# Attention output projection takes the GpSimd and Vector partial sums separately, with the matching semaphore changes in the PV stage

A Trainium2 kernel in raw Bass, reviewed for correctness before it was run.

## The reference

~~~python
import numpy as np
import jax
import jax.numpy as jnp
def _softmax(x, axis=-1):
    return jax.nn.softmax(x, axis=axis)
def _gelu(x):
    return jax.nn.gelu(x, approximate=True)
def _silu(x):
    return jax.nn.silu(x)
def _sigmoid(x):
    return jax.nn.sigmoid(x)
def _layernorm(x, axis=-1, eps=1e-05):
    m = jnp.mean(x, axis=axis, keepdims=True)
    v = jnp.var(x, axis=axis, keepdims=True)
    return (x - m) / jnp.sqrt(v + eps)
def _scatter_add(tgt, idx, src, axis=0):
    return tgt.at[idx].add(src)
def _segment_sum(src, seg, n):
    return jax.ops.segment_sum(src, seg, n)
kernel_name = 'mk_adaln_d1_jaxref_r4_8d4f0b'
def setup_inputs(seed: int=0):
    np.random.seed(seed)
    _w = jnp.asarray
    def _L0_attn_setup():
        import jax, jax.numpy as jnp
        import numpy as np
        import math
        B, L, D, H = (2, 512, 256, 16)
        def _log_sparse_mask(L):
            m = np.zeros((L, L), dtype=bool)
            for i in range(L):
                for k in range(int(math.log2(i + 1)) + 1):
                    j = i - 2 ** k
                    if j >= 0:
                        m[i, j] = True
                m[i, i] = True
            return m
        key = jax.random.key(seed)
        ks = jax.random.split(key, 9)
        s = 0.02
        return {'x': jax.random.normal(ks[0], (B, L, D), dtype=jnp.float32), 'Wq': jax.random.normal(ks[1], (D, D), dtype=jnp.float32) * s, 'bq': jnp.zeros((D,), dtype=jnp.float32), 'Wk': jax.random.normal(ks[2], (D, D), dtype=jnp.float32) * s, 'bk': jnp.zeros((D,), dtype=jnp.float32), 'Wv': jax.random.normal(ks[3], (D, D), dtype=jnp.float32) * s, 'bv': jnp.zeros((D,), dtype=jnp.float32), 'Wo': jax.random.normal(ks[4], (D, D), dtype=jnp.float32) * s, 'bo': jnp.zeros((D,), dtype=jnp.float32)}
    _L0_attn_in = _L0_attn_setup()
    def _L0_ffn_setup():
        import jax, jax.numpy as jnp
        import numpy as np
        BLOCK_SIZE = 32
        FP6_E2M3_MAX = 7.5
        def _build_fp6_e2m3_grid():
            vals = set()
            for bits in range(64):
                s = bits >> 5 & 1
                e = bits >> 3 & 3
                m = bits & 7
                v = m / 8.0 if e == 0 else (1.0 + m / 8.0) * 2.0 ** (e - 1)
                vals.add(-v if s else v)
            return np.array(sorted(vals), dtype=np.float32)
        _GRID = jnp.asarray(_build_fp6_e2m3_grid())
        def _nearest_on_grid(x, grid):
            idx = jnp.clip(jnp.searchsorted(grid, x), 0, grid.shape[0] - 1)
            idx_lo = jnp.maximum(idx - 1, 0)
            v_hi = grid[idx]
            v_lo = grid[idx_lo]
            return jnp.where(jnp.abs(x - v_lo) <= jnp.abs(x - v_hi), v_lo, v_hi)
        def _mx_quantize(t, eps=1e-30):
            rows, K = t.shape
            blocks = t.reshape(rows, K // BLOCK_SIZE, BLOCK_SIZE)
            scales = jnp.maximum(jnp.max(jnp.abs(blocks), axis=-1) / FP6_E2M3_MAX, eps)
            q = _nearest_on_grid(blocks / scales[..., None], _GRID)
            return (q, scales)
        key = jax.random.key(seed)
        k1, k2, k3 = jax.random.split(key, 3)
        x = jax.random.normal(k1, (8, 2048, 256), dtype=jnp.float32)
        weight = jax.random.normal(k2, (256, 256), dtype=jnp.float32) * 0.02
        bias = jax.random.normal(k3, (256,), dtype=jnp.float32) * 0.02
        return {'x': x, 'weight': weight, 'bias': bias}
    _L0_ffn_in = _L0_ffn_setup()
    _L0_c = _w((lambda *s: np.random.randn(*s).astype(np.float32) * 0.05)(8, 256))
    _L0_wmod = _w((lambda *s: np.random.randn(*s).astype(np.float32) * 0.05)(256, 6 * 256) * 256 ** (-0.5))
    _d = {'L0_attn_x': _L0_attn_in['x'], 'L0_attn_Wq': _L0_attn_in['Wq'], 'L0_attn_bq': _L0_attn_in['bq'], 'L0_attn_Wk': _L0_attn_in['Wk'], 'L0_attn_bk': _L0_attn_in['bk'], 'L0_attn_Wv': _L0_attn_in['Wv'], 'L0_attn_bv': _L0_attn_in['bv'], 'L0_attn_Wo': _L0_attn_in['Wo'], 'L0_attn_bo': _L0_attn_in['bo'], 'L0_ffn_weight': _L0_ffn_in['weight'], 'L0_ffn_bias': _L0_ffn_in['bias'], 'L0_c': _L0_c, 'L0_wmod': _L0_wmod}
    _x0 = _d['L0_attn_x']
    _d['L0_attn_x'] = jax.random.normal(jax.random.fold_in(jax.random.key(seed), 1), (8, 512, 256), dtype=_x0.dtype)
    del _x0
    return _d
def reference(L0_attn_x, L0_attn_Wq, L0_attn_bq, L0_attn_Wk, L0_attn_bk, L0_attn_Wv, L0_attn_bv, L0_attn_Wo, L0_attn_bo, L0_ffn_weight, L0_ffn_bias, L0_c, L0_wmod):
    def _L0_attn_ref(x, Wq, bq, Wk, bk, Wv, bv, Wo, bo):
        import jax, jax.numpy as jnp
        import numpy as np
        import math
        B, L, D, H = (2, 512, 256, 16)
        def _log_sparse_mask(L):
            m = np.zeros((L, L), dtype=bool)
            for i in range(L):
                for k in range(int(math.log2(i + 1)) + 1):
                    j = i - 2 ** k
                    if j >= 0:
                        m[i, j] = True
                m[i, i] = True
            return m
        Bx, Lx, Dx = x.shape
        dh = Dx // H
        scale = math.sqrt(dh)
        mask = jnp.asarray(_log_sparse_mask(Lx))
        q = (x @ Wq.T + bq).reshape(Bx, Lx, H, dh)
        k = (x @ Wk.T + bk).reshape(Bx, Lx, H, dh)
        v = (x @ Wv.T + bv).reshape(Bx, Lx, H, dh)
        raw = jnp.einsum('blhd,bmhd->bhlm', q, k)
        scores = jnp.where(mask, raw, 0.0) / scale
        attn = jax.nn.softmax(scores, axis=-1)
        out = jnp.einsum('bhlm,bmhd->blhd', attn, v).reshape(Bx, Lx, Dx)
        return out @ Wo.T + bo
    def _L0_ffn_ref(x, weight, bias):
        import jax, jax.numpy as jnp
        import numpy as np
        BLOCK_SIZE = 32
        FP6_E2M3_MAX = 7.5
        def _build_fp6_e2m3_grid():
            vals = set()
            for bits in range(64):
                s = bits >> 5 & 1
                e = bits >> 3 & 3
                m = bits & 7
                v = m / 8.0 if e == 0 else (1.0 + m / 8.0) * 2.0 ** (e - 1)
                vals.add(-v if s else v)
            return np.array(sorted(vals), dtype=np.float32)
        _GRID = jnp.asarray(_build_fp6_e2m3_grid())
        def _nearest_on_grid(x, grid):
            idx = jnp.clip(jnp.searchsorted(grid, x), 0, grid.shape[0] - 1)
            idx_lo = jnp.maximum(idx - 1, 0)
            v_hi = grid[idx]
            v_lo = grid[idx_lo]
            return jnp.where(jnp.abs(x - v_lo) <= jnp.abs(x - v_hi), v_lo, v_hi)
        def _mx_quantize(t, eps=1e-30):
            rows, K = t.shape
            blocks = t.reshape(rows, K // BLOCK_SIZE, BLOCK_SIZE)
            scales = jnp.maximum(jnp.max(jnp.abs(blocks), axis=-1) / FP6_E2M3_MAX, eps)
            q = _nearest_on_grid(blocks / scales[..., None], _GRID)
            return (q, scales)
        batch_shape = x.shape[:-1]
        in_features = x.shape[-1]
        x2 = x.astype(jnp.float32).reshape(-1, in_features)
        w2 = weight.astype(jnp.float32)
        xq, xs = _mx_quantize(x2)
        wq, ws = _mx_quantize(w2)
        xd = (xq * xs[..., None]).reshape(x2.shape)
        wd = (wq * ws[..., None]).reshape(w2.shape)
        out = xd @ wd.T + bias
        return out.reshape(*batch_shape, -1)
    x = L0_attn_x
    mod = (_silu(L0_c) @ L0_wmod).reshape(L0_c.shape[0], 6, 1, -1)
    sa, ca, ga, sb, cb, gb = (mod[:, 0], mod[:, 1], mod[:, 2], mod[:, 3], mod[:, 4], mod[:, 5])
    ga = (2 * (ga >= 0) - 1) * jnp.maximum(jnp.abs(ga), 0.25)
    gb = (2 * (gb >= 0) - 1) * jnp.maximum(jnp.abs(gb), 0.25)
    h = _layernorm(x, axis=-1) * (1 + ca) + sa
    x = x + ga * _L0_attn_ref(h, L0_attn_Wq, L0_attn_bq, L0_attn_Wk, L0_attn_bk, L0_attn_Wv, L0_attn_bv, L0_attn_Wo, L0_attn_bo)
    h = _layernorm(x, axis=-1) * (1 + cb) + sb
    x = x + gb * _L0_ffn_ref(h, L0_ffn_weight, L0_ffn_bias)
    return x
_drawn_inputs = setup_inputs
def setup_inputs(seed=0):
    import zlib
    import numpy as np
    out = dict(_drawn_inputs(seed))
    spreads = {'L0_attn_bq': (0.0, 0.8),
     'L0_attn_bk': (0.0, 0.8),
     'L0_attn_bv': (0.0, 0.8),
     'L0_attn_bo': (0.0, 0.33)}
    factors = {'L0_attn_Wq': 8.0,
     'L0_attn_Wk': 8.0,
     'L0_attn_Wv': 8.0,
     'L0_attn_Wo': 7.093,
     'L0_ffn_bias': 8.0}
    for name, (base, spread) in spreads.items():
        noise = np.random.default_rng([zlib.crc32(name.encode()), seed]).standard_normal(out[name].shape)
        drawn = base * np.exp(spread * noise) if base else spread * noise
        out[name] = jnp.asarray(drawn.astype(out[name].dtype))
    for name, factor in factors.items():
        out[name] = (out[name] * factor).astype(out[name].dtype)
    return out
~~~

## The kernel before

This version passed the check below.

Parts that the change does not touch are left out, as marked.

~~~python
from contextlib import ExitStack
import concourse.bass as bass
from concourse import mybir
ALU = mybir.AluOpType
ACT = mybir.ActivationFunctionType
F32 = mybir.dt.float32
F32R = mybir.dt.float32r
F8 = mybir.dt.float8e4
I32 = mybir.dt.int32
AX_X = mybir.AxisListType.X
P = 128
HEADS = 16
LN_EPS = 1e-5
BLOCK = 32
FP6_MAX = 7.5
MX_EPS = 1e-30
TO_E4M3 = 64.0
TIE_DOWN = -(2.0 ** -21) / TO_E4M3
def adaln_block(nc, x, wq, bq, wk, bk, wv, bv, wo, bo, wf, bf, cond, wmod, out):
    B, L, D = x.shape
    NT = L // P
    NC = D // P
    DH = D // HEADS
    HC = HEADS // NC
    INV_SCALE = 1.0 / float(DH) ** 0.5
    NB = D // BLOCK
    MODS = wmod.shape[1] // D
    assert P % DH == 0 and L == 512 and D == 256
    OFFS = [0]
    while 2 * max(OFFS[-1], 1) < L or OFFS[-1] == 0:
        OFFS.append(max(1, 2 * OFFS[-1]))
    NO = len(OFFS)
    assert NO == 10
    SLOT = [2 * (n % 4) + n // 4 for n in range(8)] + [8, 10]
    NS = 11
    REST = NS
    SLOTS = NS + 1
    SCOL = 192
    CHUNKS = SLOTS // 4
    QK_POOL = [3, 6, 7, 9]
    QK_DVE = [n for n in range(NO) if n not in QK_POOL]
    V_EARLY = 4
    V_AT, HT_AT, XDT_AT, FFN_AT, SUM_AT, QKP_AT = [0, 0, 1, 2], 1, 6, [8, 8, 9, 9], [2, 3, 4], [5, 5, 10]
    QK_AT = {0: [4], 1: [5], 2: [8]}
    QUANT_AT, DEQUANT_AT, RESULT_AT = 3, 4, 9
    PV_POOL = [0, 2, 4, 6, 8]
    PV_DVE = [n for n in range(NO) if n not in PV_POOL]
    ORDER = [0, 1, REST] + list(range(2, NO))
    SETS = [[0, 1, 2, 3], [4, 5, 6, 7], [8, 9]]
    GABO, GA, GB, GBBF, CB, SB = range(6)
    NROWS, NATT = 6, 2
    rows_dram = nc.dram_tensor("mod_rows", [B, NROWS, D], F32, kind="Internal")
    cols_dram = nc.dram_tensor("mod_cols", [B, P, 2 * NC], F32, kind="Internal")
    with ExitStack() as ctx:
        def sb(name, shape, dt=F32):
            return ctx.enter_context(nc.sbuf_tensor(name, shape, dt))
        def sem(name):
            return ctx.enter_context(nc.semaphore(name))
        ps01, ps23, ps45, ps67 = (ctx.enter_context(nc.psum_tensor(f"ps{i}", [P, 2, 512], F32)) for i in range(4))
# ... lines 60 to 77 left out
        pv_sums = sb("pv_sums", [P, 3, NC, L])
        acc, acc_pool, pv_dve = (pv_sums[:, i] for i in range(3))
        wmod_sb = pv_sums[:, :, :, :].rearrange("p a c l -> p (a c l)").rearrange("p (k n) -> p k n", k=NC)
        pv_pool = sb("pv_pool", [P, 2, NC, L])
# ... lines 82 to 119 left out
        w_rows = sb("w_rows", [P, CHUNKS, L], F32R)
        wo_g = sb("wo_g", [P, NC, D])
        wf_g = sb("wf_g", [P, NC, D])
        x_res = sb("x_res", [P, NT, D])
# ... lines 124 to 184 left out
        s_pv = sem("pv_product_done")
        s_pvadd = sem("pv_dve_step")
        s_pvpool = sem("pv_pool_added")
        s_o = sem("attention_out_ready")
        s_wog = sem("wo_gated")
        s_wfg = sem("wf_gated")
        s_xrb = sem("x_res_biased")
        s_yp = sem("y_in_psum")
        s_x1 = sem("x1_ready")
        s_x1b = sem("x1_biased")
# ... lines 195 to 205 left out
        CONST_SUM = 5 + 4 * NC
        CONST_BC = CONST_SUM + 3
        CONST_ALL = CONST_BC + NO - 1
        SETUP_COLS, SETUP_MOD, SETUP_WF, SETUP_ROWS = 6, 7, 13, 20
        NLN1, NRS1, NLN2, NRS2 = 3, 2, 3, 2
        NPOST = 3
        NSM = 5
        TILE = [(t // 2, (t % 2) * D) for t in range(NT)]
        QK_N, QP_N, PV_N = len(QK_DVE), len(QK_POOL), NO
        PP_N, PD_N = len(PV_POOL), len(PV_DVE)
# ... lines 216 to 219 left out
        def iterations(eng, step):
            step(-2, True, False, False, False)
            step(-1, True, True, False, False)
            step(0, True, True, True, False)
            step(1, True, True, True, True)
            with eng.Fori(2, B - 2) as b:
                step(b, True, True, True, True)
            step(B - 2, False, True, True, True)
            step(B - 1, False, False, True, True)
            step(B, False, False, False, True)
        def first(b):
            return isinstance(b, int) and b == 0
        def b_is(b, value):
            return isinstance(b, int) and b == value
        block = ctx.enter_context(nc.Block())
        @block.sync
        def _(sp):
            sp.dma_start(cond_sb[:, :], cond).then_inc(s_small, 16)
            for i, v in enumerate((bq, bk, bv)):
                sp.dma_start(bias_rows[NC * i:NC * i + NC, :], v.rearrange("(c p) -> c p", p=P)).then_inc(s_small, 16)
            wmod_v = wmod.rearrange("(k p) n -> p k n", p=P)
# ... lines 241 to 291 left out
            col_loads(2)
            step(0, True, True, False)
            with sp.Fori(1, B - 3) as b:
                step(b, True, True, True)
            step(B - 3, False, True, True)
            step(B - 2, False, True, True)
            step(B - 1, False, False, True)
            sp.wait_ge(s_outb, B)
            sp.dma_start(out[B - 1].rearrange("(t p) c -> p t c", p=P), outb[:, :, :]).then_inc(s_out, 16)
            sp.wait_ge(s_out, 16 * B)
        @block.gpsimd
        def _(pool):
# ... lines 304 to 324 left out
            nc.gpsimd.memset(sel_bc_f[:, :, :, :], 0.0).then_inc(s_const, 1)
            for part in range(2):
                pool.wait_ge(s_const, CONST_SUM + 1 + part)
                v = sel_bc_f[:, :, :, :].rearrange("p s c (g k) -> p s (c g) k", k=DH)
                nc.gpsimd.affine_select(out=v, in_=v, compare_op=ALU.not_equal, fill=1.0, base=-16 * part,
                                        pattern=[[-32, 4], [-1, HEADS], [0, DH]],
                                        channel_multiplier=1).then_inc(s_const, 1)
            for n in range(1, NO):
                nc.gpsimd.memset(prod[:, n, :, 0:OFFS[n]], 0.0).then_inc(s_const, 1)
            def gate_projection(b):
                pool.wait_ge(s_rowsa, 16 * b + 16)
                if first(b):
                    pool.wait_ge(s_wTe, 4)
                else:
                    pool.wait_ge(s_yp, b)
                nc.gpsimd.tensor_tensor(wo_g[:, :, :], wT[:, 3, :, :],
                                        rows_att[:, GA:GA + 1, :].broadcast_to([P, NC, D]), ALU.mult).then_inc(s_wog, 1)
            def bias_x(b):
# ... lines 343 to 345 left out
                nc.gpsimd.tensor_tensor(x_res_b[:, :, :], x_res[:, :, :],
                                        rows_att[:, GABO:GABO + 1, :].broadcast_to([P, NT, D]),
                                        ALU.add).then_inc(s_xrb, 1)
            def ffn_row(i):
                return rows_ffn[:, i - NATT:i - NATT + 1, :]
            def gate_ffn(b):
                if first(b):
                    pool.wait_ge(s_wTe, 5)
                else:
                    pool.wait_ge(s_ffp, b)
                nc.gpsimd.tensor_tensor(wf_g[:, :, :], wT[:, 4, :, :],
# ... lines 357 to 375 left out
            def bias_x1(b):
                pool.wait_ge(s_x1, b + 1)
                nc.gpsimd.tensor_tensor(x1_b[:, :, :], x1[:, :, :], ffn_row(GBBF).broadcast_to([P, NT, D]),
                                        ALU.add).then_inc(s_x1b, 1)
            def modulate(b):
                pool.wait_ge(s_rowsf, 16 * b + 16)
# ... lines 382 to 385 left out
                nc.gpsimd.tensor_tensor(h2[:, :, :], x1_norm[:, :, :], ffn_row(SB).broadcast_to([P, NT, D]),
                                        ALU.add).then_inc(s_h2, 1)
            def pv_add(b, j):
                n = PV_POOL[j + 1]
                o = OFFS[n]
                pool.wait_ge(s_pv, PV_N * b + n + 1)
                if j:
                    pool.wait_ge(s_pvpool, (PP_N - 1) * b + j)
                nc.gpsimd.tensor_tensor(acc_pool[:, :, o:L], acc_pool[:, :, o:L], pv_pool[:, j % 2, :, o:L],
                                        ALU.add).then_inc(s_pvpool, 1)
            def step(b, norm, pre, main, post):
                if pre:
                    qk_product(b + 1, QK_POOL[0])
                if norm and not main:
                    rstd_before(b + 2)
                if pre:
                    for n in QK_POOL[1:]:
                        qk_product(b + 1, n)
                if norm and main:
                    rstd_before(b + 2)
                if post:
# ... lines 407 to 417 left out
            iterations(pool, step)
        @block.tensor
        def _(pe):
            pe.wait_ge(s_const, 3)
            pe.wait_ge(s_cset, 3)
            for k in range(NC):
                mm = nc.tensor.transpose(ps23[:, 0, B * k:B * k + B], silu[:, P * k:P * k + P], ident[0:B, 0:B])
            mm.then_inc(s_pset, 1)
            def modulation(dst, j):
                for k in range(NC):
                    mm = nc.tensor.matmul(dst, siluT[:, k, :], wmod_sb[:, k, 512 * j:512 * j + 512],
                                          start=(k == 0), stop=(k == NC - 1))
                return mm
            pe.wait_ge(s_aset, 2)
            pe.wait_ge(s_wmod[0], 16)
            modulation(ps45[0:B, 0, :], 0).then_inc(s_pset, 1)
            pe.wait_ge(s_cset, 5)
            for j in range(2 * NC):
                mm = nc.tensor.transpose(ps23[:, 1, B * j:B * j + B], mod[:, j // NC, P * (j % NC):P * (j % NC) + P],
                                         ident[0:B, 0:B])
            pe.wait_ge(s_small, 64)
            mm = nc.tensor.transpose(ps23[:, 1, 64:64 + 3 * NC], bias_rows[:, :], ident[0:3 * NC, 0:3 * NC])
            mm.then_inc(s_pset, 1)
            def weight_transposes(i):
                if i < 4:
# ... lines 443 to 445 left out
                if i == 4:
                    pe.wait_ge(s_cset, SETUP_WF)
                ps = (ps01, ps67, ps45, ps45, ps67)[i]
                for k in range(NC):
                    for c in range(NC):
                        mm = nc.tensor.transpose(ps[:, k, P * c:P * c + P], w_raw[:, i, c, P * k:P * k + P],
                                                 ident[:, :])
                mm.then_inc(s_pset, 1)
            def other_modulation():
                pe.wait_ge(s_wmod[1], 16)
                pe.wait_ge(s_wTe, 2)
                modulation(ps67[0:B, 0, :], 1)
                modulation(ps67[0:B, 1, :], 2).then_inc(s_pset, 1)
            for i in range(3):
                weight_transposes(i)
            def h_transposes(b):
                pe.wait_ge(s_xnorm, b + 1)
                if first(b):
                    pe.wait_ge(s_cset, SETUP_COLS)
                else:
                    pe.wait_ge(s_vn, b)
                for t in range(NT):
                    for c in range(NC):
                        mm = nc.tensor.transpose(ps23[:, c, P * t:P * t + P], x_norm[:, t, P * c:P * c + P],
                                                 ident[:, :])
                mm.then_inc(s_hTp, 1)
            def qk(b, j):
                if j == 0:
                    pe.wait_ge(s_hT, b + 1)
                    if first(b):
                        pe.wait_ge(s_wTe, 3)
                    else:
                        pe.wait_ge(s_s, 2 * b)
                if j >= NC:
                    pe.wait_ge(s_qk, 2 * NC * b + j - NC + 1)
                for k in range(NC):
                    mm = nc.tensor.matmul(ps01[:, j % NC, :], wT[:, j // NC, k, P * (j % NC):P * (j % NC) + P],
                                          hT[:, k, :], start=(k == 0), stop=(k == NC - 1))
                mm.then_inc(s_qkp, 1)
            def v_piece(b, piece):
                j, k = piece // NC, piece % NC
                if piece == 0:
                    if first(b):
                        pe.wait_ge(s_hT, 1)
                    else:
                        pe.wait_ge(s_d, b)
                mm = nc.tensor.matmul(ps23[:, j, :], wT[:, 2, k, P * j:P * j + P], hT[:, k, :],
                                      start=(k == 0), stop=(k == NC - 1))
                if piece == NC * NC - 1:
                    mm.then_inc(s_vp, 1)
            def head_sums(b, which):
                pe.wait_ge(s_prod, QK_N * b + sum(n <= max(SETS[which]) for n in QK_DVE))
                pe.wait_ge(s_prodp, QP_N * b + sum(n <= max(SETS[which]) for n in QK_POOL))
                if which == 0 and first(b):
                    pe.wait_ge(s_const, CONST_ALL)
                for c in range(NC):
                    for g, n in enumerate(SETS[which]):
                        mm = nc.tensor.matmul(ps01[32 * g:32 * g + 32, which // 2, :],
                                              sel_sum[:, which % 2, c, :], prod[:, n, c, :],
                                              start=(c == 0 and which != 1), stop=(c == NC - 1 and which != 0),
                                              skip_group_check=True)
                if which == 2:
                    mm.then_inc(s_sp, 1)
            def scores_by_token(b, norm, post):
                pe.wait_ge(s_s, 2 * b + 2)
                if norm:
                    pe.wait_ge(s_hT, b + 2)
                if post:
                    pe.wait_ge(s_outb, b - 1)
                for t in range(NT):
                    col = SCOL * (t % 2)
                    nc.tensor.transpose(ps23[:, t // 2, col:col + P], s_sb[:, P * t:P * t + P], ident[:, :])
                    mm = nc.tensor.transpose(ps23[:, t // 2, col + P:col + SCOL], s2_sb[:, P * t:P * t + P],
                                             ident[0:64, 0:64])
                mm.then_inc(s_T, 1)
            def weight_rows(b, post):
                pe.wait_ge(s_lo, b + 1)
                for j in range(CHUNKS):
                    if j == 2 and post:
                        pe.wait_ge(s_x1, b)
                    dst = (ps45[:, 0, :], ps45[:, 1, :], ps67[:, 0, :])[j]
                    for t in range(NT):
                        mm = nc.tensor.transpose(
                            dst[:, P * t:P * t + P],
                            w_split[:, t, 4 * j:4 * j + 4, :, :].bitcast(F32).rearrange("p s a h -> p (s a h)"),
                            ident[:, :])
                    mm.then_inc(s_wrp, 1)
            def broadcast(b, k):
                s = REST if ORDER[k] == REST else SLOT[ORDER[k]]
                ps = (ps45, ps67)[k % 2]
                if k == 0 and first(b):
                    pe.wait_ge(s_selbc, 1)
                if k == 2 or k == 3:
                    pe.wait_ge(s_pv, PV_N * b + k - 1)
                if k == 4:
                    pe.wait_ge(s_acc0, b + 1)
                if k >= 5:
                    pe.wait_ge(s_pv, PV_N * b + k - 2)
                pe.wait_ge(s_wr, CHUNKS * b + max(s // 4 + 1, min(k + 2, CHUNKS)))
                for c in range(NC):
                    mm = nc.tensor.matmul(ps[:, c, :], sel_bc[:, s % 4, c, :], w_rows[:, s // 4, :],
                                          start=True, stop=True)
                mm.then_inc(s_bc, 1)
            def project(b):
                pe.wait_ge(s_o, b + 1)
                pe.wait_ge(s_wog, b + 1)
                for t, (k2, col) in enumerate(TILE):
                    for k in range(NC):
                        mm = nc.tensor.matmul(ps67[:, k2, col:col + D], acc[:, k, P * t:P * t + P], wo_g[:, k, :],
                                              start=(k == 0), stop=(k == NC - 1))
                mm.then_inc(s_yp, 1)
            def xd_transposes(b, norm, pre):
                pe.wait_ge(s_xd, b + 1)
                if norm:
                    pe.wait_ge(s_hT, b + 4)
                elif pre:
                    pe.wait_ge(s_vn, b + 3)
                for t in range(NT):
                    for c in range(NC):
                        mm = nc.tensor.transpose(ps23[:, c, P * t:P * t + P], xd[:, t, P * c:P * c + P], ident[:, :])
                mm.then_inc(s_xdTp, 1)
            def ffn(b, t):
                if t == 0:
                    pe.wait_ge(s_xdT, b + 1)
                    pe.wait_ge(s_wfg, b + 1)
                k2, col = TILE[t]
                for k in range(NC):
                    mm = nc.tensor.matmul(ps23[:, k2, col:col + D], xdT[:, k, P * t:P * t + P], wf_g[:, k, :],
                                          start=(k == 0), stop=(k == NC - 1))
                if t == NT - 1:
                    mm.then_inc(s_ffp, 1)
            def step(b, norm, pre, main, post):
                if post:
                    project(b - 1)
                if pre:
                    for i in range(V_EARLY):
                        v_piece(b + 1, i)
                if b_is(b, -1):
                    other_modulation()
                    weight_transposes(3)
                if main:
                    weight_rows(b, post)
                fill = [[] for _ in ORDER]
                if pre:
                    for i in range(V_EARLY, NC * NC):
                        fill[V_AT[i]] += [lambda i=i: v_piece(b + 1, i)]
                if norm:
                    fill[HT_AT if main else SUM_AT[2] + 1] += [lambda: h_transposes(b + 2)]
                if pre and not main:
                    fill[SUM_AT[2] + 1] += [lambda: scores_by_token(b + 1, norm, post)]
                if pre:
                    for i in range(3):
                        fill[SUM_AT[i]] += [lambda i=i: head_sums(b + 1, i)]
                if post:
                    fill[XDT_AT] += [lambda: xd_transposes(b - 1, norm, pre)]
                    for t in range(NT):
                        fill[FFN_AT[t]] += [lambda t=t: ffn(b - 1, t)]
                if norm:
                    for j in range(2 * NC - 1):
                        fill[QKP_AT[j]] += [lambda j=j: qk(b + 2, j)]
                if pre and main:
                    fill[NO] += [lambda: scores_by_token(b + 1, norm, post)]
                if norm:
                    fill[NO] += [lambda: qk(b + 2, 2 * NC - 1)]
                for k in range(len(ORDER)):
# ... lines 611 to 617 left out
        def evacuate_qk(act, b, j):
            act.wait_ge(s_qkp, 2 * NC * b + j + 1)
            if j == 0 and first(b):
                act.wait_ge(s_cset, SETUP_COLS)
            nc.scalar.activation((qT, kT)[j // NC][:, j % NC, :], ps01[:, j % NC, :], ACT.Identity,
# ... lines 623 to 633 left out
        def _(act):
# ... lines 635 to 639 left out
            def evacuate_weight(i):
                act.wait_ge(s_pset, 4 + i + (i >= 3))
                ps = (ps01, ps67, ps45, ps45, ps67)[i]
                nc.scalar.activation(wT[:, i, :, :], ps[:, :, 0:D], ACT.Copy).then_inc(s_wTe, 1)
            def norm(src, dst, rstd, shift, done):
# ... lines 645 to 673 left out
            def h_modulated(b):
                act.wait_ge(s_hTp, b + 1)
                if first(b):
                    act.wait_ge(s_cset, SETUP_COLS)
                    mod_cols = cols8[:, 0, :]
                else:
                    act.wait_ge(s_cols, 16 * b)
                    mod_cols = cols
# ... lines 682 to 687 left out
            def step(b, norm, pre, main, post):
# ... lines 689 to 707 left out
                if main:
                    for j in range(CHUNKS):
                        act.wait_ge(s_wrp, CHUNKS * b + j + 1)
                        src = (ps45[:, 0, :], ps45[:, 1, :], ps67[:, 0, :])[j]
                        nc.scalar.activation(w_rows[:, j, :], src, ACT.Copy).then_inc(s_wr, 1)
                if norm:
# ... lines 714 to 723 left out
                if main:
                    act.wait_ge(s_bc, (NO + 1) * b + ORDER.index(REST) + 1)
                    for c in range(NC):
                        ins = nc.scalar.activation(acc[:, c, :], ps45[:, c, :], ACT.Copy, scale=v_sum[:, c:c + 1])
                    ins.then_inc(s_acc0, 1)
                if norm:
# ... lines 730 to 750 left out
        def _(dve):
            def chain(s, per, b):
                k = [0]
                def link(ins):
# ... lines 755 to 757 left out
                return link, k
            link, k = chain(s_cset, 0, 0)
            dve.wait_ge(s_aset, 1)
            link(nc.vector.tensor_scalar(cond_e[:, :], cond_e[:, :], 1.0, None, ALU.add))
            link(nc.vector.reciprocal(cond_r[:, :], cond_e[:, :]))
            link(nc.vector.tensor_tensor(silu[:, :], cond_sb[:, :], cond_r[:, :], ALU.mult))
            dve.wait_ge(s_pset, 2)
            mod_flat = mod[:, :, :].rearrange("b m n -> b (m n)")
            link(nc.vector.tensor_copy(mod_flat[:, 0:2 * D], ps45[0:B, 0, :]))
            link(nc.vector.tensor_scalar(mod[:, 1, :], mod[:, 1, :], 1.0, None, ALU.add))
            dve.wait_ge(s_pset, 3)
            nc.vector.tensor_copy(bias_cols[:, :], ps23[:, 1, 64:64 + 3 * NC])
            link(nc.vector.tensor_copy(cols8[:, :, :], ps23[:, 1, 0:2 * NC * B].rearrange("p (j b) -> p b j", b=B)))
            assert k[0] == SETUP_COLS
            def setup_after():
                link, k = chain(s_cset, 0, 0)
                k[0] = SETUP_COLS
                dve.wait_ge(s_pset, 7)
                link(nc.vector.tensor_copy(mod_flat[:, 2 * D:], ps67[0:B, :, :].rearrange("b k n -> b (k n)")))
                assert k[0] == SETUP_MOD
                dve.wait_ge(s_w_in[4], 16)
                dve.wait_ge(s_const, 3)
                wf_b = w_raw[:, 4, :, :].rearrange("p c (g k) -> p (c g) k", k=BLOCK)
                wf_qb = wf_q[:, :].rearrange("p (g k) -> p g k", k=BLOCK)
                link(nc.vector.tensor_reduce(wf_amax[:, :], wf_b, AX_X, ALU.max, apply_absolute_value=True))
                link(nc.vector.tensor_scalar(wf_scale[:, :], wf_amax[:, :], TO_E4M3 / FP6_MAX, TO_E4M3 * MX_EPS,
                                             ALU.mult, ALU.max))
                link(nc.vector.reciprocal(wf_inv[:, :], wf_scale[:, :]))
                link(nc.vector.tensor_tensor(wf_b, wf_b, over(wf_inv[:, :], BLOCK), ALU.mult))
                link(nc.vector.tensor_scalar(wf_q[:, :], w_raw[:, 4, :, :].rearrange("p c k -> p (c k)"), TIE_DOWN,
                                             None, ALU.add, saturate=False))
                link(nc.vector.tensor_tensor(wf_b, wf_qb, over(wf_scale[:, :], BLOCK), ALU.mult))
                assert k[0] == SETUP_WF
                for i, m in enumerate((2, 5)):
                    nc.vector.tensor_scalar(sgn[:, i, :], mod[:, m, :], 0.0, 2.0, ALU.is_ge, ALU.mult)
                    link(nc.vector.tensor_scalar(mag[:, i, :], mod[:, m, :], -1.0, None, ALU.mult))
                    link(nc.vector.scalar_tensor_tensor(out=mag[:, i, :], in0=mod[:, m, :], scalar=0.25,
                                                        in1=mag[:, i, :], op0=ALU.max, op1=ALU.max))
                nc.vector.tensor_scalar(rows8[:, CB, :], mod[:, 4, :], 1.0, None, ALU.add)
                link(nc.vector.tensor_copy(rows8[:, SB, :], mod[:, 3, :]))
                link(nc.vector.scalar_tensor_tensor(out=rows8[:, GA:GB + 1, :], in0=sgn[:, :, :], scalar=-1.0,
                                                    in1=mag[:, :, :], op0=ALU.add, op1=ALU.mult))
                dve.wait_ge(s_brow, 32)
                link(nc.vector.tensor_tensor(rows8[:, GABO:GBBF + 1:GBBF - GABO, :], rows8[:, GA:GB + 1, :],
                                             brow[:, :, :], ALU.mult))
                assert k[0] == SETUP_ROWS
            def variance_after(b):
                link, k = chain(s_ln2, NLN2, b)
                dve.wait_ge(s_x1, b + 1)
                for t in range(NT):
                    nc.vector.bn_stats(stats2[:, t, :], x1[:, t, :])
                link(nc.vector.engine_nop())
                nc.vector.tensor_tensor(mean2[:, :], stats2[:, :, 1], stats2[:, :, 4], ALU.add)
                nc.vector.tensor_tensor(diff2[:, :], stats2[:, :, 1], stats2[:, :, 4], ALU.subtract)
                link(nc.vector.tensor_tensor(var2[:, :], stats2[:, :, 2], stats2[:, :, 5], ALU.add))
                nc.vector.tensor_scalar(negmean2[:, :], mean2[:, :], -0.5, None, ALU.mult)
                nc.vector.tensor_scalar(var2[:, :], var2[:, :], 1.0 / D, LN_EPS, ALU.mult, ALU.add)
                link(nc.vector.scalar_tensor_tensor(out=diff2[:, :], in0=diff2[:, :], scalar=0.25, in1=diff2[:, :],
                                                    op0=ALU.mult, op1=ALU.mult))
                nc.vector.tensor_tensor(var2[:, :], var2[:, :], diff2[:, :], ALU.add).then_inc(s_var2, 1)
                assert k[0] == NLN2
            def qk_product(b, n):
# ... lines 820 to 826 left out
            def residual(b):
                dve.wait_ge(s_yp, b + 1)
                dve.wait_ge(s_xrb, b + 1)
                if not first(b):
                    dve.wait_ge(s_x1b, b)
                nc.vector.tensor_tensor(x1[:, :, :], by_token(ps67), x_res_b[:, :, :], ALU.add).then_inc(s_x1, 1)
            def block_maxima(b):
                dve.wait_ge(s_h2, b + 1)
                nc.vector.tensor_reduce(amax[:, :], h2[:, :, :].rearrange("p t (g k) -> p (t g) k", k=BLOCK), AX_X,
                                        ALU.max, apply_absolute_value=True).then_inc(s_post, 1)
            def quantise(b):
                link, k = chain(s_post, NPOST, b)
                k[0] = 1
                dve.wait_ge(s_post, NPOST * b + 1)
# ... lines 841 to 845 left out
                    dve.wait_ge(s_xdTp, b)
                nc.vector.tensor_tensor(zq[:, :].rearrange("p (g k) -> p g k", k=BLOCK),
                                        h2[:, :, :].rearrange("p t (g k) -> p (t g) k", k=BLOCK),
                                        over(mx_inv[:, :], BLOCK), ALU.mult).then_inc(s_z, 1)
            def dequantise(b):
                dve.wait_ge(s_const, 1)
                dve.wait_ge(s_q8, b + 1)
                nc.vector.tensor_tensor(xd[:, :, :].rearrange("p t (g k) -> p (t g) k", k=BLOCK),
                                        q8[:, :].rearrange("p (g k) -> p g k", k=BLOCK),
                                        over(mx_scale[:, :], BLOCK), ALU.mult).then_inc(s_xd, 1)
            def result(b):
                dve.wait_ge(s_ffp, b + 1)
                dve.wait_ge(s_x1b, b + 1)
                if not first(b):
                    dve.wait_ge(s_out, 16 * b)
                nc.vector.tensor_tensor(outb[:, :, :], by_token(ps23), x1_b[:, :, :], ALU.add).then_inc(s_outb, 1)
            def scores_view(k2, order):
                v = ps23[:, k2, 0:2 * SCOL].rearrange("p (t s h) -> p t s h", t=2, h=HEADS)[:, :, 0:NS, :]
                return v.rearrange(f"p t s h -> {order}")
            def softmax_max(b):
                link, k = chain(s_sm, NSM, b)
                dve.wait_ge(s_T, b + 1)
                for k2 in range(2):
                    ins = nc.vector.tensor_reduce(mx[:, 2 * k2:2 * k2 + 2, :], scores_view(k2, "p t h s"), AX_X,
                                                  ALU.max)
                link(ins)
                nc.vector.tensor_scalar(mx0[:, :, :], mx[:, :, :], 0.0, None, ALU.max).then_inc(s_max, 1)
                dve.wait_ge(s_max, b + 1)
                for k2 in range(2):
                    ins = nc.vector.tensor_tensor(
                        d[:, 2 * k2:2 * k2 + 2, :, :], scores_view(k2, "p t s h"),
                        mx0[:, 2 * k2:2 * k2 + 2, :].unsqueeze(2).broadcast_to([P, 2, NS, HEADS]), ALU.subtract)
                ins.then_inc(s_d, 1)
            def per_head(v, n):
                return v[:, :, :].unsqueeze(2).broadcast_to([P, NT, n, HEADS])
            def softmax_weights(b):
                link, k = chain(s_sm, NSM, b)
                k[0] = 1
                dve.wait_ge(s_em, b + 1)
                dve.wait_ge(s_e, b + 1)
                link(nc.vector.tensor_tensor(w[:, :, 0:NS, :], e[:, :, :, :], per_head(em, NS), ALU.subtract))
                link(nc.vector.tensor_reduce(z_sum[:, :, :], w[:, :, 0:NS, :].rearrange("p t s h -> p t h s"), AX_X,
                                             ALU.add))
                link(nc.vector.scalar_tensor_tensor(out=z_all[:, :, :], in0=em[:, :, :], scalar=float(L),
                                                    in1=z_sum[:, :, :], op0=ALU.mult, op1=ALU.add))
                link(nc.vector.reciprocal(z_inv[:, :, :], z_all[:, :, :]))
                nc.vector.tensor_tensor(w[:, :, REST, :], em[:, :, :], z_inv[:, :, :], ALU.mult)
                nc.vector.tensor_tensor(w[:, :, 0:NS, :], w[:, :, 0:NS, :], per_head(z_inv, NS),
                                        ALU.mult).then_inc(s_w, 1)
                assert k[0] == NSM
            def softmax_low(b):
                dve.wait_ge(s_hi, b + 1)
                nc.vector.tensor_tensor(w_split[:, :, :, 1, :], w[:, :, :, :],
                                        w_split[:, :, :, 0, :].bitcast(F32), ALU.subtract).then_inc(s_lo, 1)
            def pv(b, between):
                link, k = chain(s_pvadd, PD_N, b)
                jp = 0
                for n in range(NO):
                    o = OFFS[n]
                    k_pos = ORDER.index(n)
                    ps = (ps45, ps67)[k_pos % 2]
                    dve.wait_ge(s_bc, (NO + 1) * b + k_pos + 1)
                    if n == 0:
                        dve.wait_ge(s_v, 2 * b + 1)
                        dst = acc_pool
                        if not first(b):
                            dve.wait_ge(s_o, b)
                    elif n in PV_POOL:
                        dst = pv_pool[:, jp % 2]
                        if jp >= 2:
                            dve.wait_ge(s_pvpool, (PP_N - 1) * b + jp - 1)
                        jp += 1
                    else:
                        dst = pv_dve
                    dst = dst[:, :, :]
                    nc.vector.tensor_tensor(dst[:, :, o:L], ps[:, :, o:L], vT[:, :, 0:L - o],
                                            ALU.mult).then_inc(s_pv, 1)
                    between(n)
                    if n in PV_DVE:
                        if n == PV_DVE[0]:
                            dve.wait_ge(s_acc0, b + 1)
                        dve.wait_ge(s_pv, PV_N * b + n + 1)
                        link(nc.vector.tensor_tensor(acc[:, :, o:L], acc[:, :, o:L], pv_dve[:, :, o:L], ALU.add))
                dve.wait_ge(s_pvpool, (PP_N - 1) * (b + 1))
                nc.vector.tensor_tensor(acc[:, :, :], acc[:, :, :], acc_pool[:, :, :], ALU.add).then_inc(s_o, 1)
            def step(b, norm, pre, main, post):
                def between(n):
                    if pre:
                        for m in QK_AT.get(n, []):
                            qk_product(b + 1, m)
                    if post and n == QUANT_AT:
                        block_maxima(b - 1)
                        quantise(b - 1)
                    if post and n == DEQUANT_AT:
                        dequantise(b - 1)
                    if post and n == RESULT_AT:
                        result(b - 1)
                if main:
                    softmax_max(b)
                if pre:
                    qk_product(b + 1, QK_DVE[0])
                if main:
                    softmax_weights(b)
                if pre:
                    qk_product(b + 1, QK_DVE[1])
                if main:
                    softmax_low(b)
                if pre:
                    qk_product(b + 1, QK_DVE[2])
                if post:
                    residual(b - 1)
                    variance_after(b - 1)
                if main:
                    pv(b, between)
                else:
                    for n in range(NO):
                        between(n)
                if b_is(b, -1):
                    setup_after()
            iterations(dve, step)
_INS = ["L0_attn_x", "L0_attn_Wq", "L0_attn_bq", "L0_attn_Wk", "L0_attn_bk", "L0_attn_Wv", "L0_attn_bv", "L0_attn_Wo",
        "L0_attn_bo", "L0_ffn_weight", "L0_ffn_bias", "L0_c", "L0_wmod"]
def kernel(**inputs):
    import numpy as np
    import concourse.bacc as bacc
    from concourse.bass_utils import run_bass_kernel_spmd
    nc = bacc.Bacc("TRN2", target_bir_lowering=False, num_devices=1)
    arrays, args = {}, []
    for name in _INS:
        a = np.ascontiguousarray(inputs[name])
        arrays[f"in_{name}"] = a
        args.append(nc.dram_tensor(f"in_{name}", a.shape, mybir.dt.from_np(a.dtype), kind="ExternalInput").ap())
    out = nc.dram_tensor("out_x", arrays["in_L0_attn_x"].shape, F32, kind="ExternalOutput").ap()
    adaln_block(nc, *args, out)
    r = run_bass_kernel_spmd(nc, [arrays], core_ids=[0])
    return r.results[0]["out_x"]
~~~

## The change

The final Vector add that merged `acc_pool` into `acc` is removed, and the projection adds the two partial sums itself by running both through `wo_g` into the same PSUM tiles. TensorE can start on the GpSimd half as soon as `s_pvpool` says it is complete, while VectorE finishes its own last add. `s_o` now fires on the last Vector add, and the reuse of `acc_pool` is guarded by the projection's own completion, `s_yp`.

~~~diff
--- before.py
+++ after.py
@@ -546,14 +546,18 @@
                     mm = nc.tensor.matmul(ps[:, c, :], sel_bc[:, s % 4, c, :], w_rows[:, s // 4, :],
                                           start=True, stop=True)
                 mm.then_inc(s_bc, 1)
             def project(b):
-                pe.wait_ge(s_o, b + 1)
                 pe.wait_ge(s_wog, b + 1)
-                for t, (k2, col) in enumerate(TILE):
-                    for k in range(NC):
-                        mm = nc.tensor.matmul(ps67[:, k2, col:col + D], acc[:, k, P * t:P * t + P], wo_g[:, k, :],
-                                              start=(k == 0), stop=(k == NC - 1))
+                pe.wait_ge(s_pvpool, (PP_N - 1) * (b + 1))
+                for i, part in enumerate((acc_pool, acc)):
+                    if i == 1:
+                        pe.wait_ge(s_o, b + 1)
+                    for t, (k2, col) in enumerate(TILE):
+                        for k in range(NC):
+                            mm = nc.tensor.matmul(ps67[:, k2, col:col + D], part[:, k, P * t:P * t + P],
+                                                  wo_g[:, k, :], start=(i == 0 and k == 0),
+                                                  stop=(i == 1 and k == NC - 1), skip_group_check=True)
                 mm.then_inc(s_yp, 1)
             def xd_transposes(b, norm, pre):
                 pe.wait_ge(s_xd, b + 1)
                 if norm:
@@ -897,9 +901,9 @@
                 dve.wait_ge(s_hi, b + 1)
                 nc.vector.tensor_tensor(w_split[:, :, :, 1, :], w[:, :, :, :],
                                         w_split[:, :, :, 0, :].bitcast(F32), ALU.subtract).then_inc(s_lo, 1)
             def pv(b, between):
-                link, k = chain(s_pvadd, PD_N, b)
+                link, k = chain(s_pvadd, PD_N - 1, b)
                 jp = 0
                 for n in range(NO):
                     o = OFFS[n]
                     k_pos = ORDER.index(n)
@@ -908,9 +912,9 @@
                     if n == 0:
                         dve.wait_ge(s_v, 2 * b + 1)
                         dst = acc_pool
                         if not first(b):
-                            dve.wait_ge(s_o, b)
+                            dve.wait_ge(s_yp, b)
                     elif n in PV_POOL:
                         dst = pv_pool[:, jp % 2]
                         if jp >= 2:
                             dve.wait_ge(s_pvpool, (PP_N - 1) * b + jp - 1)
@@ -924,11 +928,13 @@
                     if n in PV_DVE:
                         if n == PV_DVE[0]:
                             dve.wait_ge(s_acc0, b + 1)
                         dve.wait_ge(s_pv, PV_N * b + n + 1)
-                        link(nc.vector.tensor_tensor(acc[:, :, o:L], acc[:, :, o:L], pv_dve[:, :, o:L], ALU.add))
-                dve.wait_ge(s_pvpool, (PP_N - 1) * (b + 1))
-                nc.vector.tensor_tensor(acc[:, :, :], acc[:, :, :], acc_pool[:, :, :], ALU.add).then_inc(s_o, 1)
+                        add = nc.vector.tensor_tensor(acc[:, :, o:L], acc[:, :, o:L], pv_dve[:, :, o:L], ALU.add)
+                        if n < PV_DVE[-1]:
+                            link(add)
+                        else:
+                            add.then_inc(s_o, 1)
             def step(b, norm, pre, main, post):
                 def between(n):
                     if pre:
                         for m in QK_AT.get(n, []):
~~~

## The check

The check is the build for the chip, then a run in the instruction-level simulator with its race detector on. The run must end, and the outputs must be finite and agree with the reference within bounds. The ways it can end:

A. it passes
B. a data race: two accesses to the same memory (SBUF, PSUM or DRAM) that nothing orders, a PSUM bank conflict among them
C. a semaphore race: a wait that different increments can meet, or an increment or clear that is not ordered with a wait and can change what the wait sees
D. deadlock or hang: instructions wait on each other for ever, whether the build finds the cycle, the simulator stops, or the run times out
E. NaN or inf turns up in an output or on the way
F. wrong values: finite, but they differ from the reference by more than the check allows
G. a read of memory that was never written or still holds another tile's data, or an access out of bounds
H. the build refuses the kernel: no space, an operand or instruction that the hardware rules do not allow, or a check of the builder such as low-precision accumulation
I. the chip stops the program with an error

## The review, before the run

**PSUM accumulation in `project` (highest risk).** `TILE` is `[(0,0),(0,256),(1,0),(1,256)]`, so tokens t=0 and t=1 share one 2 KiB bank of `ps67`, and t=2 and t=3 share the other. All outputs span 128 partitions. The loops now run part, then t, then k, with `start=(i == 0 and k == 0)`.

The Trainium skill's "PSUM — Partial Sum Buffer" page states that a starting matmul clears the written bits of the whole 2 KiB bank on every quadrant it writes. It leaves the data in place, and a later non-starting matmul overwrites wherever the bit is clear. Tracing bank 0:

- i=0, t=0, k=0 starts, writes columns 0–255 and sets their bits. k=1 adds.
- i=0, t=1, k=0 starts and clears the bits of all 512 columns, then sets 256–511. k=1 adds. Columns 0–255 hold the `acc_pool` product with clear bits.
- i=1, t=0, k=0 does not start. Its bits are clear, so it overwrites, and the `acc_pool` product is lost. k=1 adds onto the `acc` product only.
- i=1, t=1 finds its bits set and adds correctly.

Bank 1 behaves the same way, so t=2 is wrong and t=3 is right. In every batch, tokens 0–127 and 256–383 lose `acc_pool @ wo_g`.

The old nest finished both k of one t before the next t started, so the bank-wide clear did no harm. `ffn` still has that order. `head_sums` interleaves starts safely because each `g` writes its own 32-partition quadrant. `skip_group_check=True` silences the check that could have objected.

**Size of the error.** `acc_pool` holds n = 0, 2, 4, 6, 8, that is offsets 0, 2, 8, 32 and 128: half of the sparse attention terms, the token itself included. The query and key weights are scaled by 8, so these terms carry much of the softmax. The gate is at least 0.25 in magnitude. The loss feeds `x1`, the second layernorm and the FFN, so it is far above rounding. The stale product is overwritten by finite data, so no NaN appears.

**`ps67` written before `s_o`.** The last broadcast into `ps67` is k=9, which is n=8. The fourth `pv_add` waits `s_pv >= 10b+9`, so `s_pvpool >= 4(b+1)` implies that VectorE has read it. Product n=9 reads `ps45`. There is no bank conflict.

**`acc_pool` read by TensorE.** VectorE writes it at n=0, and GpSimd adds after `s_pv >= 10b+3`. TensorE waits for all four adds with `pe.wait_ge(s_pvpool, (PP_N - 1) * (b + 1))`. Ordered.

**`acc_pool` reuse.** `dve.wait_ge(s_yp, b)` waits for `project(b-1)`. `residual(b-1)` already waited for that value earlier in the same step, so it adds no new cycle.

**`pv_pool` reuse.** The removed Vector wait on `s_pvpool` covered the first two slots of the next batch. The order now runs `s_pvpool`, `project`, `s_yp`, VectorE. Ordered.

**`acc` and `pv_dve`.** The n=9 add no longer waits on itself, but `project` waits `s_o >= b+1`, and VectorE waits for `s_yp` before reusing `pv_dve`. ScalarE's next write of `acc` follows `s_bc` from a broadcast later than `project` in TensorE order. Ordered.

**Counts.** `PV_DVE` is [1,3,5,7,9]. Four links match `PD_N - 1` = 4, and n=9 gives one `s_o` per batch. `s_pvpool` gains four per batch and `s_yp` one. These hold in the peeled trips and in the `Fori` trips.

**Deadlock.** TensorE now waits directly on what it used to wait on through VectorE. GpSimd finishes `pv_add(b-1)` in the previous step. No cycle.

**Shapes and dtypes.** `acc_pool` and `acc` are equal fp32 slices of `pv_sums`, and the operand slices are unchanged.

The place that deserves the least trust is the `start` flag over two column groups of one bank, left open across the `i` loop.

A 6%, B 3%, C 1%, D 1%, E 1%, F 85%, G 1%, H 2%, I 0%

Forecast: F

## The result

The version gave wrong values.

~~~text
output 0 (8, 512, 256): relative error 3.734e-01 (under 2e-2 is asked for); farthest at (2, 383, 179): 0.7895228862762451 for 5.707404613494873
~~~

## The repair

A later version passed the same check. Against the failing version:

~~~diff
--- before.py
+++ after.py
@@ -34,19 +34,19 @@
     SLOT = [2 * (n % 4) + n // 4 for n in range(8)] + [8, 10]
     NS = 11
     REST = NS
     SLOTS = NS + 1
     SCOL = 192
     CHUNKS = SLOTS // 4
     QK_POOL = [3, 6, 7, 9]
     QK_DVE = [n for n in range(NO) if n not in QK_POOL]
     V_EARLY = 4
-    V_AT, HT_AT, XDT_AT, FFN_AT, SUM_AT, QKP_AT = [0, 0, 1, 2], 1, 6, [8, 8, 9, 9], [2, 3, 4], [5, 5, 10]
+    V_AT, HT_AT, XDT_AT, FFN_AT, SUM_AT, QKP_AT = [0, 0, 0, 1], 1, 6, [8, 8, 9, 9], [2, 3, 4], [5, 5, 10]
     QK_AT = {0: [4], 1: [5], 2: [8]}
     QUANT_AT, DEQUANT_AT, RESULT_AT = 3, 4, 9
     PV_POOL = [0, 2, 4, 6, 8]
     PV_DVE = [n for n in range(NO) if n not in PV_POOL]
     ORDER = [0, 1, REST] + list(range(2, NO))
     SETS = [[0, 1, 2, 3], [4, 5, 6, 7], [8, 9]]
     GABO, GA, GB, GBBF, CB, SB = range(6)
     NROWS, NATT = 6, 2
     rows_dram = nc.dram_tensor("mod_rows", [B, NROWS, D], F32, kind="Internal")
@@ -543,26 +543,33 @@
                     pe.wait_ge(s_pv, PV_N * b + k - 2)
                 pe.wait_ge(s_wr, CHUNKS * b + max(s // 4 + 1, min(k + 2, CHUNKS)))
                 for c in range(NC):
                     mm = nc.tensor.matmul(ps[:, c, :], sel_bc[:, s % 4, c, :], w_rows[:, s // 4, :],
                                           start=True, stop=True)
                 mm.then_inc(s_bc, 1)
             def project(b):
                 pe.wait_ge(s_wog, b + 1)
                 pe.wait_ge(s_pvpool, (PP_N - 1) * (b + 1))
-                for i, part in enumerate((acc_pool, acc)):
-                    if i == 1:
-                        pe.wait_ge(s_o, b + 1)
-                    for t, (k2, col) in enumerate(TILE):
-                        for k in range(NC):
-                            mm = nc.tensor.matmul(ps67[:, k2, col:col + D], part[:, k, P * t:P * t + P],
-                                                  wo_g[:, k, :], start=(i == 0 and k == 0),
-                                                  stop=(i == 1 and k == NC - 1), skip_group_check=True)
+                def half(t, part, start):
+                    k2, col = TILE[t]
+                    for k in range(NC):
+                        mm = nc.tensor.matmul(ps67[:, k2, col:col + D], part[:, k, P * t:P * t + P], wo_g[:, k, :],
+                                              start=start and k == 0, stop=not start and k == NC - 1)
+                    return mm
+                half(0, acc_pool, True)
+                half(2, acc_pool, True)
+                pe.wait_ge(s_o, b + 1)
+                half(0, acc, False)
+                half(1, acc_pool, True)
+                half(1, acc, False)
+                half(2, acc, False)
+                half(3, acc_pool, True)
+                mm = half(3, acc, False)
                 mm.then_inc(s_yp, 1)
             def xd_transposes(b, norm, pre):
                 pe.wait_ge(s_xd, b + 1)
                 if norm:
                     pe.wait_ge(s_hT, b + 4)
                 elif pre:
                     pe.wait_ge(s_vn, b + 3)
                 for t in range(NT):
                     for c in range(NC):
~~~

## Which parts matter

Each of these was run through the same check:

- only the part of the repair at lines 43 to 43 (from `V_AT, HT_AT, XDT_AT, FFN_AT, SUM_AT, QKP_AT = [0, 0, 1, 2], 1, 6, [8, `) of the failing version: gave wrong values, as before
- only the part of the repair at lines 552 to 559 (from `for i, part in enumerate((acc_pool, acc)):`) of the failing version: passed the check

## Why

The fault is in the rewritten `project`. It runs both parts over all four token tiles, `for i, part in enumerate((acc_pool, acc)):` outside `for t, (k2, col) in enumerate(TILE):`, with `start=(i == 0 and k == 0)`. An accumulation group for one tile therefore stays open from the `i=0` pass to the `i=1` pass, while other tiles start in between.

`TILE` is `[(0,0), (0,256), (1,0), (1,256)]` for `D = 256`. Each `k2` of `ps67` is 512 fp32 columns, which is one 2 KiB bank. Tiles t=0 and t=1 share bank 0, and t=2 and t=3 share bank 1. Every output covers all 128 partitions.

The Trainium skill's page "PSUM — Partial Sum Buffer" states that a starting matmul clears the written bits of the whole bank on the quadrants it writes. The data stays. A later matmul without the flag overwrites where the bit is clear.

For bank 0 the order is:

1. `i=0, t=0`: starts, and columns 0–255 hold the `acc_pool` product with their bits set.
2. `i=0, t=1`: starts, clears the bits of all 512 columns, then sets those of 256–511.
3. `i=1, t=0, k=0`: does not start, finds clear bits on 0–255 and overwrites. The `acc_pool` product is gone. `k=1` adds to the `acc` product only.
4. `i=1, t=1`: finds its bits set and adds correctly.

Bank 1 repeats this, so t=2 loses its half and t=3 is right. In each batch, tokens 0–127 and 256–383 lose `acc_pool @ wo_g`. That is the share of the offsets `OFFS[n]` (0, 2, 8, 32 and 128) for the n in `PV_POOL = [0, 2, 4, 6, 8]`, the token itself among them. What is left is finite, and only the comparison objects.

The message agrees. The farthest point is `(2, 383, 179)`, and token 383 is the last row of tile t=2, one of the two damaged tiles. The relative error of 3.734e-01 is far above the bound and fits a missing half rather than rounding. The message names one element only, so the pattern over the other tokens follows from the trace and is not printed.

The repair of `project` restores one open group at a time in each bank of `ps67`. `half(0, acc_pool, True)` and `half(2, acc_pool, True)` open one group in each bank. After `pe.wait_ge(s_o, b + 1)`, `half(0, acc, False)` finishes tile 0 before `half(1, acc_pool, True)` clears bank 0. Likewise `half(2, acc, False)` finishes tile 2 before `half(3, acc_pool, True)`. No clear then falls on an unfinished sum of `project`, and the data of a finished one survives the clear.

This cures the fault and keeps part of the early start: two of the four `acc_pool` halves still come before the wait. The part at lines 552 to 559 alone passed.

The change of `V_AT` from `[0, 0, 1, 2]` to `[0, 0, 0, 1]` has nothing to do with it. Alone it gave wrong values, and the other part passes without it.

The repair also drops `skip_group_check=True`. No run separates that from the reordering. Whether the failing order would have been refused without the argument is also not shown (not run).

## On a chip

It would do harm on a chip: tiles 0 and 2 would lose their `acc_pool` half, with wrong numbers and no error raised. This rests on the PSUM skill page, which gives the bank-wide clear as measured on trn2 and says that only a comparison against a reference catches it.

## The review in hindsight

The review forecast F and named the cause. The deciding step was to turn `TILE` into banks and follow the written bits in issue order: "i=0, t=1, k=0 starts and clears the bits of all 512 columns", then "Its bits are clear, so it overwrites". It also derived which tokens suffer, "tokens 0–127 and 256–383", and the reported worst element, token 383, lies in that set.

Setting the new nest beside the old one, where both `k` of a tile finished before the next tile started, showed why the same `start` placement had been harmless before.

One sentence goes further than the evidence: "`skip_group_check=True` silences the check that could have objected". Nothing printed shows what that check would have said of this order. The forecast did not depend on it.

## What to carry to other kernels

When a matmul accumulation is split into passes, list which output tiles share a PSUM bank and quadrant, and follow the written bits in issue order. On trn2 a start on one column range clears the bits of its neighbours in the bank on the quadrants it writes, so an open neighbour is overwritten by its next matmul instead of added to. Finish one group in a bank and quadrant before starting the next there; a start leaves the bits of other banks alone, which is why the repaired `project` can hold tiles 0 and 2 open together.
